# Recurrence phase: gating of the state readout split across the Vector, Scalar and GpSimd engines, with double-buffered gate factors and gated states

A Trainium2 kernel in raw Bass, reviewed for correctness before it was run.

## The reference

~~~python
import numpy as np
import jax
import jax.numpy as jnp
def _softmax(x, axis=-1):
    return jax.nn.softmax(x, axis=axis)
def _gelu(x):
    return jax.nn.gelu(x, approximate=True)
def _silu(x):
    return jax.nn.silu(x)
def _sigmoid(x):
    return jax.nn.sigmoid(x)
def _layernorm(x, axis=-1, eps=1e-05):
    m = jnp.mean(x, axis=axis, keepdims=True)
    v = jnp.var(x, axis=axis, keepdims=True)
    return (x - m) / jnp.sqrt(v + eps)
def _scatter_add(tgt, idx, src, axis=0):
    return tgt.at[idx].add(src)
def _segment_sum(src, seg, n):
    return jax.ops.segment_sum(src, seg, n)
kernel_name = 'mk_perceiver_d1_seqx_r2_a12592'
def setup_inputs(seed: int=0):
    np.random.seed(seed)
    _w = jnp.asarray
    def _rec_inputs():
        import jax
        import jax.numpy as jnp
        _rk = jax.random.key(seed)
        x = 7.22e-05 + 1 * jax.random.normal(jax.random.fold_in(_rk, 1), (32, 32, 512), jnp.float32)
        _lenS = 32 - jax.random.randint(jax.random.fold_in(_rk, 7), (32,), 0, max(1, 32 // 4) + 1, jnp.int32)
        _lenS2 = 257 - jax.random.randint(jax.random.fold_in(_rk, 8), (32,), 0, max(1, 257 // 4) + 1, jnp.int32)
        _ctx_768P = jax.random.normal(jax.random.fold_in(_rk, 11), (32, 16, 384), jnp.float32)
        _ctx_768c = jax.random.dirichlet(jax.random.fold_in(_rk, 511), 0.3 * jnp.ones((16,), jnp.float32), (32, 257))
        _ctx_768t = jnp.einsum('bsk,bkd->bsd', _ctx_768c, _ctx_768P)
        _ctx_768t = _ctx_768t * jax.lax.rsqrt(jnp.mean(jnp.square(_ctx_768t)) + 1e-12) * 0.953939
        ctx_768 = 2.09791e-05 + 1.00001 * (_ctx_768t + 0.3 * jax.random.normal(jax.random.fold_in(_rk, 611), (32, 257, 384), jnp.float32))
        _validS = jnp.arange(32)[None, :] < _lenS[:, None]
        _validS2 = jnp.arange(257)[None, :] < _lenS2[:, None]
        _causal = jnp.tril(jnp.ones((32, 32), dtype=bool))
        mask_BxS_bk0 = jnp.logical_not(jnp.broadcast_to(_validS[:, :], (32, 32)))
        return (x, ctx_768, mask_BxS_bk0)
    x, ctx_768, mask_BxS_bk0 = _rec_inputs()
    def _L0_xattn_setup():
        import jax, jax.numpy as jnp
        import numpy as np
        NUM_HEADS = 16
        key = jax.random.key(seed)
        k1, k2, k3, k4, k5 = jax.random.split(key, 5)
        B, N, C = (4, 1024, 512)
        N2, Cy = (512, 384)
        x = jax.random.normal(k1, (B, N, C), dtype=jnp.float32)
        y = jax.random.normal(k2, (B, N2, Cy), dtype=jnp.float32)
        pad_mask = jax.random.randint(k3, (B, N), 0, 2).astype(jnp.bool_)
        Wq = jax.random.normal(k4, (C, C), dtype=jnp.float32) * C ** (-0.5)
        Wkv = jax.random.normal(k5, (2 * C, Cy), dtype=jnp.float32) * Cy ** (-0.5)
        return {'x': x, 'y': y, 'pad_mask': pad_mask, 'Wq': Wq, 'Wkv': Wkv}
    _L0_xattn_all = _L0_xattn_setup()
    _L0_xattn_in = {k: v for k, v in _L0_xattn_all.items() if k in ('Wq', 'Wkv')}
    del _L0_xattn_all
    def _L0_attn_setup():
        import jax, jax.numpy as jnp
        import numpy as np
        B, L, D, H, DK, DV = (2, 512, 512, 16, 64, 64)
        EPS = 1e-05
        def _silu(x):
            return x * jax.nn.sigmoid(x)
        key = jax.random.key(seed)
        ks = jax.random.split(key, 16)
        w = lambda k, shp: jax.random.normal(k, shp, dtype=jnp.float32) * 0.02
        return {'hidden_states': jax.random.normal(ks[0], (B, L, D), jnp.float32), 'Wq': w(ks[1], (D, H * DK)), 'bq': jnp.zeros((H * DK,), jnp.float32), 'Wk': w(ks[2], (D, H * DK)), 'bk': jnp.zeros((H * DK,), jnp.float32), 'Wv': w(ks[3], (D, H * DV)), 'bv': jnp.zeros((H * DV,), jnp.float32), 'Wb': w(ks[4], (D, H)), 'bb': jnp.zeros((H,), jnp.float32), 'Wfd': w(ks[5], (D, H)), 'bfd': jnp.zeros((H,), jnp.float32), 'fast_decay_bias': jnp.full((H,), -1.0, jnp.float32), 'Wsd': w(ks[6], (D, H)), 'bsd': jnp.zeros((H,), jnp.float32), 'slow_decay_bias': jnp.full((H,), 2.0, jnp.float32), 'Wfg': w(ks[7], (D, H)), 'bfg': jnp.zeros((H,), jnp.float32), 'Wsg': w(ks[8], (D, H)), 'bsg': jnp.zeros((H,), jnp.float32), 'Wg': w(ks[9], (D, H * DV)), 'bg': jnp.zeros((H * DV,), jnp.float32), 'onorm_w': jnp.ones((DV,), jnp.float32), 'Wo': w(ks[10], (H * DV, D)), 'bo': jnp.zeros((D,), jnp.float32), 'resonance_flux': jnp.float32(0.05)}
    _L0_attn_all = _L0_attn_setup()
    _L0_attn_in = {k: v for k, v in _L0_attn_all.items() if k in ('Wq', 'bq', 'Wk', 'bk', 'Wv', 'bv', 'Wb', 'bb', 'Wfd', 'bfd', 'fast_decay_bias', 'Wsd', 'bsd', 'slow_decay_bias', 'Wfg', 'bfg', 'Wsg', 'bsg', 'Wg', 'bg', 'onorm_w', 'Wo', 'bo', 'resonance_flux')}
    del _L0_attn_all
    def _L0_ffn_setup():
        import jax, jax.numpy as jnp
        import numpy as np
        NUM_EXPERTS = 8
        TOP_K = 2
        B, T, D, F = (4, 1024, 512, 1408)
        key = jax.random.key(seed)
        ks = jax.random.split(key, 5)
        return {'x': jax.random.normal(ks[0], (B, T, D), dtype=jnp.float32), 'router_w': jax.random.normal(ks[1], (D, NUM_EXPERTS), dtype=jnp.float32) * 0.02, 'gate_proj': jax.random.normal(ks[2], (NUM_EXPERTS, D, F), dtype=jnp.float32) * 0.02, 'up_proj': jax.random.normal(ks[3], (NUM_EXPERTS, D, F), dtype=jnp.float32) * 0.02, 'down_proj': jax.random.normal(ks[4], (NUM_EXPERTS, F, D), dtype=jnp.float32) * 0.02}
    _L0_ffn_all = _L0_ffn_setup()
    _L0_ffn_in = {k: v for k, v in _L0_ffn_all.items() if k in ('router_w', 'gate_proj', 'up_proj', 'down_proj')}
    del _L0_ffn_all
    return {'x': x, 'ctx_768': ctx_768, 'mask_BxS_bk0': mask_BxS_bk0, 'L0_xattn_Wq': _L0_xattn_in['Wq'], 'L0_xattn_Wkv': _L0_xattn_in['Wkv'], 'L0_attn_Wq': _L0_attn_in['Wq'], 'L0_attn_bq': _L0_attn_in['bq'], 'L0_attn_Wk': _L0_attn_in['Wk'], 'L0_attn_bk': _L0_attn_in['bk'], 'L0_attn_Wv': _L0_attn_in['Wv'], 'L0_attn_bv': _L0_attn_in['bv'], 'L0_attn_Wb': _L0_attn_in['Wb'], 'L0_attn_bb': _L0_attn_in['bb'], 'L0_attn_Wfd': _L0_attn_in['Wfd'], 'L0_attn_bfd': _L0_attn_in['bfd'], 'L0_attn_fast_decay_bias': _L0_attn_in['fast_decay_bias'], 'L0_attn_Wsd': _L0_attn_in['Wsd'], 'L0_attn_bsd': _L0_attn_in['bsd'], 'L0_attn_slow_decay_bias': _L0_attn_in['slow_decay_bias'], 'L0_attn_Wfg': _L0_attn_in['Wfg'], 'L0_attn_bfg': _L0_attn_in['bfg'], 'L0_attn_Wsg': _L0_attn_in['Wsg'], 'L0_attn_bsg': _L0_attn_in['bsg'], 'L0_attn_Wg': _L0_attn_in['Wg'], 'L0_attn_bg': _L0_attn_in['bg'], 'L0_attn_onorm_w': _L0_attn_in['onorm_w'], 'L0_attn_Wo': _L0_attn_in['Wo'], 'L0_attn_bo': _L0_attn_in['bo'], 'L0_attn_resonance_flux': _L0_attn_in['resonance_flux'], 'L0_ffn_router_w': _L0_ffn_in['router_w'], 'L0_ffn_gate_proj': _L0_ffn_in['gate_proj'], 'L0_ffn_up_proj': _L0_ffn_in['up_proj'], 'L0_ffn_down_proj': _L0_ffn_in['down_proj']}
def reference(x, ctx_768, mask_BxS_bk0, L0_xattn_Wq, L0_xattn_Wkv, L0_attn_Wq, L0_attn_bq, L0_attn_Wk, L0_attn_bk, L0_attn_Wv, L0_attn_bv, L0_attn_Wb, L0_attn_bb, L0_attn_Wfd, L0_attn_bfd, L0_attn_fast_decay_bias, L0_attn_Wsd, L0_attn_bsd, L0_attn_slow_decay_bias, L0_attn_Wfg, L0_attn_bfg, L0_attn_Wsg, L0_attn_bsg, L0_attn_Wg, L0_attn_bg, L0_attn_onorm_w, L0_attn_Wo, L0_attn_bo, L0_attn_resonance_flux, L0_ffn_router_w, L0_ffn_gate_proj, L0_ffn_up_proj, L0_ffn_down_proj):
    import jax
    import jax.numpy as jnp
    def _L0_xattn_ref(x, y, pad_mask, Wq, Wkv):
        import jax, jax.numpy as jnp
        import numpy as np
        NUM_HEADS = 16
        B, N, C = x.shape
        N2 = y.shape[1]
        H = NUM_HEADS
        d = C // H
        scale = d ** (-0.5)
        q = (x @ Wq.T).reshape(B, N, H, d).transpose(0, 2, 1, 3)
        kv = (y @ Wkv.T).reshape(B, N2, 2, H, d).transpose(2, 0, 3, 1, 4)
        k, v = (kv[0], kv[1])
        attn = jnp.einsum('bhnd,bhmd->bhnm', q * scale, k)
        attn = jnp.where(pad_mask[:, None, :, None], attn, jnp.float32(-1000000000.0))
        attn = jax.nn.softmax(attn, axis=-1)
        out = jnp.einsum('bhnm,bhmd->bhnd', attn, v)
        return out.transpose(0, 2, 1, 3).reshape(B, N, C)
    def _L0_attn_ref(hidden_states, Wq, bq, Wk, bk, Wv, bv, Wb, bb, Wfd, bfd, fast_decay_bias, Wsd, bsd, slow_decay_bias, Wfg, bfg, Wsg, bsg, Wg, bg, onorm_w, Wo, bo, resonance_flux):
        import jax, jax.numpy as jnp
        import numpy as np
        B, L, D, H, DK, DV = (2, 512, 512, 16, 64, 64)
        EPS = 1e-05
        def _silu(x):
            return x * jax.nn.sigmoid(x)
        Bn, Ln, Dn = hidden_states.shape
        hs = hidden_states
        q = _silu(hs @ Wq + bq).reshape(Bn, Ln, H, DK).transpose(0, 2, 1, 3)
        k = _silu(hs @ Wk + bk).reshape(Bn, Ln, H, DK).transpose(0, 2, 1, 3)
        v = _silu(hs @ Wv + bv).reshape(Bn, Ln, H, DV).transpose(0, 2, 1, 3)
        beta = jax.nn.sigmoid(hs @ Wb + bb).transpose(0, 2, 1)
        fd = jax.nn.sigmoid(hs @ Wfd + bfd + fast_decay_bias).transpose(0, 2, 1)
        sd = jax.nn.sigmoid(hs @ Wsd + bsd + slow_decay_bias).transpose(0, 2, 1)
        fg = jax.nn.sigmoid(hs @ Wfg + bfg).transpose(0, 2, 1)
        sg = jax.nn.sigmoid(hs @ Wsg + bsg).transpose(0, 2, 1)
        q = q * jax.lax.rsqrt(jnp.sum(q * q, axis=-1, keepdims=True) + 1e-06)
        k = k * jax.lax.rsqrt(jnp.sum(k * k, axis=-1, keepdims=True) + 1e-06)
        xs = (q.transpose(2, 0, 1, 3), k.transpose(2, 0, 1, 3), v.transpose(2, 0, 1, 3), beta.transpose(2, 0, 1), fd.transpose(2, 0, 1), sd.transpose(2, 0, 1), fg.transpose(2, 0, 1), sg.transpose(2, 0, 1))
        S0 = jnp.zeros((Bn, H, DK, DV), hs.dtype)
        rf = resonance_flux
        def _cap(S):
            n = jnp.sqrt(jnp.sum(S * S, axis=(-2, -1), keepdims=True))
            return S / jnp.maximum(1.0, n / float(DK))
        def step(carry, x):
            S_f, S_s = carry
            qt, kt, vt, bt, fdt, sdt, fgt, sgt = x
            S_f = fdt[..., None, None] * S_f
            S_s = sdt[..., None, None] * S_s
            err_f = vt - jnp.einsum('bhk,bhkv->bhv', kt, S_f)
            err_s = vt - jnp.einsum('bhk,bhkv->bhv', kt, S_s)
            bkt = bt[..., None, None] * kt[..., :, None]
            S_f = S_f + bkt * err_f[..., None, :]
            S_s = S_s + bkt * err_s[..., None, :]
            S_fc = _cap(S_f + rf * S_s)
            S_sc = _cap(S_s + rf * S_f)
            ot = fgt[..., None] * jnp.einsum('bhk,bhkv->bhv', qt, S_fc) + sgt[..., None] * jnp.einsum('bhk,bhkv->bhv', qt, S_sc)
            return ((S_fc, S_sc), ot)
        _, o = jax.lax.scan(step, (S0, S0), xs)
        o = o.transpose(1, 0, 2, 3)
        g = (hs @ Wg + bg).reshape(Bn, Ln, H, DV)
        o = o * jax.lax.rsqrt(jnp.mean(o * o, axis=-1, keepdims=True) + EPS)
        o = o * onorm_w * _silu(g)
        o = o.reshape(Bn, Ln, H * DV) @ Wo + bo
        return o
    def _L0_ffn_ref(x, router_w, gate_proj, up_proj, down_proj):
        import jax, jax.numpy as jnp
        import numpy as np
        NUM_EXPERTS = 8
        TOP_K = 2
        B, T, D, F = (4, 1024, 512, 1408)
        scores = jnp.einsum('btd,de->bte', x, router_w).astype(jnp.float32)
        probs = jax.nn.softmax(scores, axis=-1)
        routing_weights, routing_idx = jax.lax.top_k(probs, TOP_K)
        routing_weights = (routing_weights / jnp.sum(routing_weights, axis=-1, keepdims=True)).astype(x.dtype)
        one_hot = jax.nn.one_hot(routing_idx, NUM_EXPERTS, dtype=x.dtype)
        expert_w = jnp.einsum('btke,btk->bte', one_hot, routing_weights)
        dispatched = jnp.einsum('btd,btke->bted', x, one_hot)
        gate = jnp.einsum('bted,edf->btef', dispatched, gate_proj)
        up = jnp.einsum('bted,edf->btef', dispatched, up_proj)
        acts = jax.nn.silu(gate) * up
        expert_out = jnp.einsum('btef,efd->bted', acts, down_proj)
        return jnp.einsum('bted,bte->btd', expert_out, expert_w)
    x = x + _L0_xattn_ref(_layernorm(x, axis=-1), ctx_768, mask_BxS_bk0, L0_xattn_Wq, L0_xattn_Wkv)
    x = x + _L0_attn_ref(_layernorm(x, axis=-1), L0_attn_Wq, L0_attn_bq, L0_attn_Wk, L0_attn_bk, L0_attn_Wv, L0_attn_bv, L0_attn_Wb, L0_attn_bb, L0_attn_Wfd, L0_attn_bfd, L0_attn_fast_decay_bias, L0_attn_Wsd, L0_attn_bsd, L0_attn_slow_decay_bias, L0_attn_Wfg, L0_attn_bfg, L0_attn_Wsg, L0_attn_bsg, L0_attn_Wg, L0_attn_bg, L0_attn_onorm_w, L0_attn_Wo, L0_attn_bo, L0_attn_resonance_flux)
    x = x + _L0_ffn_ref(_layernorm(x, axis=-1), L0_ffn_router_w, L0_ffn_gate_proj, L0_ffn_up_proj, L0_ffn_down_proj)
    return x
_drawn_inputs = setup_inputs
def setup_inputs(seed=0):
    import zlib
    import numpy as np
    out = dict(_drawn_inputs(seed))
    spreads = {'L0_attn_bq': (0.0, 0.1),
     'L0_attn_bk': (0.0, 0.1),
     'L0_attn_bv': (0.0, 0.1),
     'L0_attn_bb': (0.0, 2.0),
     'L0_attn_bfd': (0.0, 2.0),
     'L0_attn_fast_decay_bias': (-1.0, 0.6),
     'L0_attn_bsd': (0.0, 2.0),
     'L0_attn_slow_decay_bias': (2.0, 0.6),
     'L0_attn_bfg': (0.0, 2.0),
     'L0_attn_bsg': (0.0, 2.0),
     'L0_attn_bg': (0.0, 0.1),
     'L0_attn_onorm_w': (1.0, 0.6),
     'L0_attn_bo': (0.0, 0.1)}
    factors = {'L0_attn_Wb': 2.87,
     'L0_attn_Wfd': 8.0,
     'L0_attn_Wsd': 4.966,
     'L0_attn_Wfg': 8.0,
     'L0_attn_Wsg': 8.0}
    for name, (base, spread) in spreads.items():
        noise = np.random.default_rng([zlib.crc32(name.encode()), seed]).standard_normal(out[name].shape)
        drawn = base * np.exp(spread * noise) if base else spread * noise
        out[name] = jnp.asarray(drawn.astype(out[name].dtype))
    for name, factor in factors.items():
        out[name] = (out[name] * factor).astype(out[name].dtype)
    return out
~~~

## The kernel before

This version passed the check below.

Parts that the change does not touch are left out, as marked.

~~~python
from contextlib import ExitStack, contextmanager
import concourse.bass as bass
from concourse import mybir
F32 = mybir.dt.float32
F32R = mybir.dt.float32r
U8 = mybir.dt.uint8
I32 = mybir.dt.int32
ALU = mybir.AluOpType
ACT = mybir.ActivationFunctionType
AX = mybir.AxisListType
P = 128
B, N, C = 32, 32, 512
TOK = B * N
NT = TOK // P
BT = P // N
KC = C // P
M, CY = 257, 384
KY = CY // P
HX, DX = 16, 32
HG = P // DX
H, DK = 16, 64
HC = H * DK // P
HALF = TOK // 2
TH = HALF // P
SG = B * H // P
BS = P // H
W = 8
NZ = 10
QT = BS * N
PSI = 8
PROD = 2 * SG * sum(W * min(x + W, N - 1) for x in range(0, N, W))
CAP_SCALE = 1.0 / DK ** 2
E, F = 8, 1408
FC = F // P
BLK = 256
RING = 4
NB = -(-F // BLK)
TILES = (2 * TOK + E * (P - 1)) // P
NG = 5
EPS = 1e-5
@contextmanager
def cleared_semaphores(nc):
    made = []
    def sem(name):
        made.append(nc.alloc_semaphore(name))
# ... lines 46 to 49 left out
class Chain:
    def __init__(self, eng, sem):
        self.eng, self.sem, self.n, self.base = eng, sem, 0, 0
    def mark(self, ins):
        self.n += 1
        ins.then_inc(self.sem, 1)
        return self.n
    def need(self, n):
        self.eng.wait_ge(self.sem, self.base + n)
    def link(self, ins):
        self.n += 1
        ins.then_inc(self.sem, 1)
        self.eng.wait_ge(self.sem, self.base + self.n)
def layer_norm(nc, tag, x_nat, xnT, ident, psum, row_scale=None, x_in=None, before=None, xn=None):
    with ExitStack() as ctx:
        sb = lambda name, shape: ctx.enter_context(nc.sbuf_tensor(tag + name, shape, F32))
        sem = lambda name: ctx.enter_context(nc.semaphore(tag + name))
# ... lines 67 to 72 left out
        with nc.Block() as block:
# ... lines 74 to 77 left out
            @block.gpsimd
            def _(pool):
                if "gpsimd" in b:
                    b["gpsimd"](pool)
            @block.vector
            def _(dve):
# ... lines 84 to 86 left out
                for t in range(NT):
                    if x_in is not None:
                        dve.wait_ge(x_in[t], 16)
                    ins = nc.vector.bn_stats(stats[:, t, :], x_nat[:, t, :])
                ch.link(ins)
                for t in range(NT):
                    ins = nc.vector.bn_aggr(mv[:, t, :], stats[:, t, :])
                ch.link(ins)
                nc.vector.tensor_scalar(var[:, :], mv[:, :, 1], EPS, None, ALU.add).then_inc(var_ready, 1)
                dve.wait_ge(std_ready, 1)
# ... lines 97 to 121 left out
def second_norm(nc, x_nat, xnT, stats, oT, ident, psum):
    with ExitStack() as ctx:
        sb = lambda name, shape: ctx.enter_context(nc.sbuf_tensor("n2_" + name, shape, F32))
        sem = lambda name: ctx.enter_context(nc.semaphore("n2_" + name))
# ... lines 126 to 129 left out
        RING = 4
        with nc.Block() as block:
# ... lines 132 to 144 left out
            def _(dve):
                link = Chain(dve, own).link
                for t in range(NT - 1):
                    ins = nc.vector.bn_aggr(mv[:, t, :], stats[:, t, :])
                dve.wait_ge(res_ready, 1)
                link(nc.vector.tensor_tensor(x_nat[:, NT - 1, :], x_nat[:, NT - 1, :], psum[7], ALU.add))
# ... lines 151 to 166 left out
def cross_attention(nc, d, ps, ident, x_nat, xnT, mask_scale, load_first_weights):
    with ExitStack() as ctx:
        sb = lambda name, shape: ctx.enter_context(nc.sbuf_tensor(name, shape, F32))
# ... lines 170 to 181 left out
        sbr = lambda name, shape: ctx.enter_context(nc.sbuf_tensor(name, shape, F32R))
        wkv_hi, wkv_lo = sbr("xa_wkv_hi", [P, KY, 2 * C]), sbr("xa_wkv_lo", [P, KY, 2 * C])
        ctx_hi, ctx_lo = ([sbr(f"ctx_{n}{s}", [P, KY, 2, M - 1]) for s in range(2)] for n in ("hi", "lo"))
        mask_u8 = ctx.enter_context(nc.sbuf_tensor("mask_u8", [P, NT], U8))
# ... lines 186 to 192 left out
        def load(sp):
# ... lines 194 to 199 left out
            load_context(sp, 0)
        def constants(pool):
            ones = nc.gpsimd.memset(ident[:, :], 0.0)
            ones.then_inc(consts, 1)
            pool.wait_ge(consts, 1)
            nc.gpsimd.affine_select(out=ident[:, :], in_=ident[:, :], compare_op=ALU.not_equal, fill=1.0, base=0,
                                    pattern=[[-1, P]], channel_multiplier=1).then_inc(consts, 1)
            nc.gpsimd.memset(block_mask[:, :, :], 0.0).then_inc(consts, 1)
            pool.wait_ge(consts, 3)
            for h in range(HG):
                nc.gpsimd.memset(block_mask[h * DX:(h + 1) * DX, h, :], 1.0).then_inc(consts, 1)
# ... lines 211 to 268 left out
def attend(nc, d, ps, ident, wkv_hi, wkv_lo, k_last, v_last, same_token, ctx_hi, ctx_lo, block_mask, qT, oT,
           load_context, split_hi, split_lo, ctx_in, hi_done, lo_done, x_nat, stats, load_first_weights):
    with ExitStack() as ctx:
        sb = lambda name, shape: ctx.enter_context(nc.sbuf_tensor(name, shape, F32))
# ... lines 273 to 498 left out
def project(nc, d, ps, ident, xnT, G, gt, phi, wz, rf, w_k, bias, wk_in):
    with ExitStack() as ctx:
        sb = lambda name, shape: ctx.enter_context(nc.sbuf_tensor(name, shape, F32))
        sem = lambda name: ctx.enter_context(nc.semaphore(name))
# ... lines 503 to 525 left out
        JOBS = 3 * HC + 1
        KQ_PAIRS, V_PAIRS = 4, 3
        PAIRS = 2 * (KQ_PAIRS + V_PAIRS)
        PJ_BANK = [0, 1, 7]
        SPLIT = 16
        def bc(ap, shape):
            return ap.to_broadcast([P] + shape)
        def kq_pair(t, j):
# ... lines 534 to 536 left out
        with nc.Block() as block:
            @block.sync
            def _(sp):
# ... lines 540 to 549 left out
                for q in range(SG):
# ... lines 551 to 564 left out
                    for i in range(BS):
                        b = q * BS + i
                        rows = slice(i * H, (i + 1) * H)
                        sp.dma_start(G[rows, q, :, 0:2, :].rearrange("h i e n -> h i (e n)"),
                                     d["gram_kq"][b * N:(b + 1) * N, :].rearrange("i (h e) -> h i e", h=H)).then_inc(loaded[q], 16)
                        sp.dma_start(gt[rows, q, :, :],
                                     d["gates"].rearrange("(g h) t -> h g t", h=H)[:, :, b * N:(b + 1) * N]).then_inc(loaded[q], 16)
                    for t in tiles:
# ... lines 573 to 587 left out
            @block.gpsimd
            def _(pool):
                nc.gpsimd.memset(g_bias2[:, :], 0.0).then_inc(zeroed, 1)
                nc.gpsimd.memset(head_cols[:, :, :], 0.0).then_inc(consts, 1)
                pool.wait_ge(consts, 1)
                for c in range(HC):
                    for a in range(2):
                        nc.gpsimd.memset(head_cols[a * DK:(a + 1) * DK, c, 2 * c + a:2 * c + a + 1], 1.0).then_inc(consts, 1)
                pool.wait_ge(consts, 1 + 2 * HC)
                nc.gpsimd.memset(half_low[:, :, :], 0.0).then_inc(masked, 1)
                pool.wait_ge(masked, 1)
                for x in range(W):
                    if x:
# ... lines 601 to 673 left out
            def take_kq(eng, copy, a, t, j):
# ... lines 675 to 679 left out
                for b in range(BT):
                    rows = slice(b * N, (b + 1) * N)
                    ins = copy(gram[t % 2][rows, 2 * j:2 * j + 2, a, :, :], bank[rows, :, :, b, :])
                ins.then_inc(pair_dve if a == 0 else pair_act, 1)
            def take_v(eng, copy, a, t, j):
                m = v_pair(t, j)
# ... lines 686 to 695 left out
                for b in range(BT):
                    rows = slice(b * N, (b + 1) * N)
                    ins = copy(gram_v[t % 2][rows, j * 4:(j + 1) * 4, a, :], bank.rearrange("p (i b n) -> p i b n", i=4, b=BT)[rows, :, b, :])
                ins.then_inc(used, 1)
            @block.scalar
            def _(act):
# ... lines 702 to 740 left out
            def _(dve):
# ... lines 742 to 764 left out
                def norms(g):
                    dve.wait_ge(loaded[g], 16 * 2 * BS)
                    ts(rkq[:, 0, :], diag(g, 0), 1e-6, None, ALU.add)
                    ts(rkq[:, 1, :], gt[:, g, NG, :], 1e-6, None, ALU.add).then_inc(root_ready, 1)
                def diag(g, e):
                    flat = G[:, g, :, :, :].rearrange("p i e n -> p (i e n)")
                    return flat[:, e * N:e * N + (N - 1) * (3 * N + 1) + 1:3 * N + 1]
                def prepare(g):
                    beta, rk, rq = gt[:, g, 0, :], rkq[:, 0, :], rkq[:, 1, :]
                    dve.wait_ge(root_done, g + 1)
                    link(nc.vector.reciprocal(rkq[:, :, :], inv[:, :, :]))
                    link(tt(rho[:, :], beta, rk, ALU.mult))
                    link(tt(bk2[:, :], rho[:, :], rk, ALU.mult))
                    for x in range(0, N, W):
                        tt(bk[:, x:x + W, 0:x + W], G[:, g, x:x + W, 0, 0:x + W], bc(bk2[:, x:x + W, None], [W, x + W]), ALU.mult)
                    link(tt(kap[:, :], bk2[:, :], beta, ALU.mult))
                    link(tt(kap[:, :], kap[:, :], diag(g, 0), ALU.mult))
# ... lines 782 to 786 left out
                    link(tt(tmp[:, :], tmp[:, :], rk, ALU.mult))
                    nc.vector.tensor_copy(cf[:, :, 2:6], bc(tmp[:, :, None], [N, 4]))
                    for x in range(6, 9):
                        ts(cf[:, :, x], beta, 0.0, 1.0, ALU.mult, ALU.add)
                    for x in range(2):
                        nc.vector.tensor_copy(phi[:, x, g, :], rho[:, :])
                        link(tt(gt[:, g, 3 + x, :], gt[:, g, 3 + x, :], rq, ALU.mult))
                def with_values(g):
                    dve.wait_ge(v_loaded[g], 16 * BS)
                    dve.wait_ge(masked, 2 * W)
                    link(tt(cf[:, :, 9], kap[:, :], diag(g, 2), ALU.mult))
                    for x in range(0, N, W):
                        vv = G[:, g, x:x + W, 2, x:x + W]
                        tt(vv, vv, half_low[:, :, :], ALU.mult)
                    link(tt(wz[:, g, :, :, :], bc(cf[:, :, None, :], [N, 3, NZ]), bc(mix[:, None, :, :], [N, 3, NZ]), ALU.mult))
                def solve(g, steps):
                    ready = [None, None]
                    for i in steps:
# ... lines 805 to 810 left out
                        for e, lo, part in parts:
                            if ready[e]:
                                need(ready[e])
                            made[e] = mark(tt(part, bc(bk[:, i, 0:i][:, :, None], [i, N - lo]), bc(G[:, g, i, e, lo:N][:, None, :], [i, N - lo]), ALU.mult))
                        for e, lo, part in parts:
                            need(made[e])
# ... lines 817 to 825 left out
                    if q >= 2:
                        with_values(q - 2)
                    if q:
                        prepare(q - 1)
                        solve(q - 1, first)
                    dve.wait_ge(qq_mm, (q + 1) * HC)
                    if q:
                        dve.wait_ge(gates_out, 32 * q)
                    nc.vector.tensor_copy(qq[:, :], ps[6][0:H, 0:QT]).then_inc(qq_used, 1)
                    for t in (2 * q, 2 * q + 1):
                        for j in range(KQ_PAIRS):
                            take_kq(dve, nc.vector.tensor_copy, 0, t, j)
                    if q:
                        solve(q - 1, rest)
                    for t in (2 * q, 2 * q + 1):
                        for j in range(V_PAIRS):
                            take_v(dve, nc.vector.tensor_copy, 0, t, j)
                norms(SG - 1)
                with_values(SG - 2)
                prepare(SG - 1)
                solve(SG - 1, range(N - 1, 0, -1))
                with_values(SG - 1)
def recurrence(nc, d, ps, xnT, G, gt, phi, wz, rf, gate, wg, wo_in):
    with ExitStack() as ctx:
        sb = lambda name, shape: ctx.enter_context(nc.sbuf_tensor(name, shape, F32))
        sem = lambda name: ctx.enter_context(nc.semaphore(name))
        bg, ones = sb("bg_row", [1, HC, P]), sb("ones_row", [1, P])
        outw = sb("r_outw", [P, SG, N, N])
        blank = outw[:, 0, 0:C // N, :].rearrange("p j t -> p (j t)")
        prod = sb("r_prod", [P, PROD])
        z, zz, n2 = sb("r_z", [P, NZ, SG]), sb("r_zz", [P, SG, 3, NZ]), sb("r_n2", [P, 3, SG])
        pr, vp = [sb(f"r_pr{i}", [P, 2, SG, N]) for i in range(2)], sb("r_vp", [P, 2, SG, N])
        zr, sc = sb("r_zr", [P, 4, SG]), sb("r_sc", [P, 6, SG])
        dots = sb("r_dots", [P, 2, 2, SG, N])
        psi = [sb(f"r_psi{i}", [P, 2, SG, N]) for i in range(PSI)]
        cap = [sb(f"r_cap{i}", [P, 2, SG]) for i in range(PSI)]
        nm, root = sb("r_nm", [P, 2, SG]), sb("r_root", [P, 2, SG])
        cg, outs, outsum = sb("r_cg", [P, 2, SG]), sb("r_outs", [P, 2, SG, N]), sb("r_outsum", [P, SG, N])
        own, zeroed, psi_ready, out_done, stored = sem("r_own2"), sem("r_zeroed"), sem("r_psir"), sem("r_outd"), sem("r_stored")
        nm_ready, root_ready, blank_out = sem("r_nmr"), sem("r_rootr"), sem("r_blank_out")
        g_in, g_done, g_used, blocks_zero = sem("g_in"), sem("g_done"), sem("g_used"), sem("blocks_zero")
        POOL_STEPS = 4
        LATE = 8
        def bc(ap, shape):
            return ap.to_broadcast([P] + shape)
        with nc.Block() as block:
            @block.sync
            def _(sp):
                sp.dma_start(wg[:, :, :], d["Wg"].rearrange("(k p) n -> p k n", p=P)).then_inc(g_in, 16)
                for c in range(HC):
                    sp.dma_start(bg[:, c, :], d["bg"].rearrange("p c -> c p")[c:c + 1, :],
                                 allow_slow_non_contiguous=True).then_inc(g_in, 16)
                sp.wait_ge(zeroed, 4)
                sp.dma_start(d["x_slots"].rearrange("(s p) c -> p s c", p=P),
                             blank[:, None, :].to_broadcast([P, TILES, C])).then_inc(blank_out, 16)
                sp.dma_start(d["y_slots"][(TILES - 1) * P:TILES * P, :], blank).then_inc(blank_out, 16)
                sp.wait_ge(blank_out, 32)
                sp.wait_ge(g_done, 2 * NT)
                sp.dma_start(wg[:, :, :].rearrange("p k n -> p (k n)").rearrange("p (c n) -> p c n", c=HC),
                             d["Wo"].rearrange("(c p) n -> p c n", p=P)).then_inc(wo_in, 16)
                sp.wait_ge(out_done, N * POOL_STEPS)
                for s in range(SG):
                    sp.dma_start(d["outw"][s * P:(s + 1) * P, :], outw[:, s, :, :].rearrange("p j t -> p (j t)")).then_inc(stored, 16)
                sp.wait_ge(stored, 16 * SG)
                sp.wait_ge(blocks_zero, 1)
            @block.gpsimd
            def _(pool):
                nc.gpsimd.memset(z[:, 0:NZ - 1, :], 0.0).then_inc(zeroed, 1)
                nc.gpsimd.memset(z[:, NZ - 1:NZ, :], 1.0).then_inc(zeroed, 1)
                nc.gpsimd.memset(ones[:, :], 1.0).then_inc(zeroed, 1)
                nc.gpsimd.memset(outw[:, :, :, :], 0.0).then_inc(zeroed, 1)
                pool.wait_ge(zeroed, 4)
                pool.wait_ge(blank_out, 32)
                for t in range(N):
                    u, m, n = t % PSI, t + 1, t * POOL_STEPS
                    if t == N - 3:
                        pool.wait_ge(g_done, 2 * NT)
                        nc.gpsimd.memset(xnT[:, :, :], 0.0).then_inc(blocks_zero, 1)
                    pool.wait_ge(psi_ready, t + 1)
                    nc.gpsimd.tensor_tensor(cg[:, :, :], cap[u][:, :, :], gt[:, :, 3:5, t].rearrange("p s e -> p e s"),
                                            ALU.mult).then_inc(out_done, 1)
                    pool.wait_ge(out_done, n + 1)
                    nc.gpsimd.tensor_tensor(outs[:, :, :, 0:m], psi[u][:, :, :, 0:m], bc(cg[:, :, :, None], [2, SG, m]),
                                            ALU.mult).then_inc(out_done, 1)
                    pool.wait_ge(out_done, n + 2)
                    nc.gpsimd.tensor_tensor(outsum[:, :, 0:m], outs[:, 0, :, 0:m], outs[:, 1, :, 0:m], ALU.add).then_inc(out_done, 1)
                    pool.wait_ge(out_done, n + 3)
                    nc.gpsimd.tensor_tensor(outw[:, :, 0:m, t], outsum[:, :, 0:m], G[:, :, 0:m, 1, t], ALU.mult).then_inc(out_done, 1)
            @block.tensor
            def _(pe):
                pe.wait_ge(g_in, 16 * (HC + 1))
                pe.wait_ge(zeroed, 3)
                for n in range(2 * NT):
                    t, hf = n // 2, n % 2
                    if n >= 8:
                        pe.wait_ge(g_used, n - 7)
                    for k in range(KC):
                        pe.matmul(ps[n % 8], xnT[:, k, t * P:(t + 1) * P], wg[:, k, hf * 512:(hf + 1) * 512], start=(k == 0), stop=False)
                    pe.matmul(ps[n % 8], ones[:, :], bg[:, hf * 4:(hf + 1) * 4, :].rearrange("o c p -> o (c p)"),
                              start=False, stop=True).then_inc(g_done, 1)
            @block.scalar
            def _(act):
                for t in range(N):
                    act.wait_ge(nm_ready, t + 1)
                    nc.scalar.activation(root[:, :, :], nm[:, :, :], ACT.Sqrt).then_inc(root_ready, 1)
                    n = t - LATE
                    if 0 <= n < 2 * NT:
                        act.wait_ge(g_done, n + 1)
                        nc.scalar.copy(gate[:, n // 2, (n % 2) * 8:(n % 2 + 1) * 8, :].rearrange("p h k -> p (h k)"), ps[n % 8]).then_inc(g_used, 1)
                act.wait_ge(g_used, 2 * NT)
                for t in range(NT):
                    rows = gate[:, t, :, :].rearrange("p h k -> p (h k)")
                    nc.scalar.activation(rows, rows, ACT.Silu)
            @block.vector
            def _(dve):
                ch = Chain(dve, own)
                mark, need = ch.mark, ch.need
                tt, ts, red = nc.vector.tensor_tensor, nc.vector.tensor_scalar, nc.vector.tensor_reduce
                stt = nc.vector.scalar_tensor_tensor
                rf1 = rf[:, 0:1]
                dve.wait_ge(zeroed, 2)
                def spread_states(t):
                    u, m = t % PSI, t + 1
                    if t >= PSI:
                        dve.wait_ge(out_done, (t - PSI + 1) * POOL_STEPS)
                    stt(psi[u][:, 0, :, 0:m], phi[:, 1, :, 0:m], rf1, phi[:, 0, :, 0:m], ALU.mult, ALU.add)
                    return mark(stt(psi[u][:, 1, :, 0:m], phi[:, 0, :, 0:m], rf1, phi[:, 1, :, 0:m], ALU.mult, ALU.add))
                def weights(t):
                    return mark(tt(pr[t % 2][:, :, :, 0:t], psi[(t - 1) % PSI][:, :, :, 0:t], bc(G[:, None, :, 0:t, 0, t], [2, SG, t]), ALU.mult))
                need(spread_states(0))
                pr_ready = weights(1)
                z_ready = dots_ready = None
                for t in range(N):
                    u, m, nxt = t % PSI, t + 1, t + 1
                    rows, parts, at = [], [], 0
                    if nxt < N:
                        need(pr_ready)
                        rows = [(x, min(x + W, nxt + 1), min(x + W, nxt)) for x in range(0, nxt + 1, W)]
                        for lo, hi, cols in rows:
                            size = 2 * SG * (hi - lo) * cols
                            parts.append(prod[:, at:at + size].rearrange("p (a s i j) -> p a s i j", a=2, s=SG, i=hi - lo))
                            at += size
                    def products(x, a):
                        if x < len(rows):
                            lo, hi, cols = rows[x]
                            ins = tt(parts[x][:, a], G[:, :, lo:hi, 2, 0:cols], bc(pr[nxt % 2][:, a, :, None, 0:cols], [SG, hi - lo, cols]), ALU.mult)
                            return mark(ins)
                    def sums(x):
                        if x < len(rows):
                            lo, hi, cols = rows[x]
                            need(made[x])
                            return mark(red(vp[:, :, :, lo:hi].rearrange("p a s i -> p (a s) i"),
                                            parts[x].rearrange("p a s i j -> p (a s) i j"), AX.X, ALU.add))
                        return summed
                    made = [None] * 4
                    if dots_ready is not None:
                        need(dots_ready)
                        raw = mark(red(zr[:, :, :], dots[:, :, :, :, 0:t].rearrange("p a b s t -> p (a b) s t"), AX.X, ALU.add))
                        products(0, 0)
                        need(raw)
                        z_ready = mark(tt(z[:, 2:6, :], zr[:, :, :], sc[:, 2:6, :], ALU.mult))
                    else:
                        products(0, 0)
                    made[0] = products(0, 1)
                    if z_ready is not None:
                        need(z_ready)
                    terms = mark(tt(zz[:, :, :, :], wz[:, :, t, :, :],
                                    bc(z[:, :, :].rearrange("p k s -> p s k")[:, :, None, :], [SG, 3, NZ]), ALU.mult))
                    products(1, 0)
                    need(terms)
                    norms = mark(red(n2[:, :, :].rearrange("p r s -> p s r"), zz[:, :, :, :], AX.X, ALU.add))
                    made[1] = products(1, 1)
                    need(norms)
                    ts(nm[:, :, :], n2[:, 0:3:2, :], 0.0, None, ALU.max).then_inc(nm_ready, 1)
                    products(2, 0)
                    made[2] = products(2, 1)
                    products(3, 0)
                    made[3] = products(3, 1)
                    summed = None
                    summed = sums(0)
                    dve.wait_ge(root_ready, t + 1)
                    root_kept = mark(ts(root[:, :, :], root[:, :, :], 1.0, None, ALU.max))
                    summed = sums(1)
                    need(root_kept)
                    nc.vector.reciprocal(cap[u][:, :, :], root[:, :, :]).then_inc(psi_ready, 1)
                    if nxt == N:
                        break
                    summed = sums(2)
                    dve.wait_ge(psi_ready, t + 1)
                    cd_ready = mark(tt(sc[:, 0:2, :], cap[u][:, :, :], gt[:, :, 1:3, nxt].rearrange("p s e -> p e s"), ALU.mult))
                    summed = sums(3)
                    need(cd_ready)
                    phi_ready = mark(tt(phi[:, :, :, 0:m], psi[u][:, :, :, 0:m], bc(sc[:, 0:2, :, None], [2, SG, m]), ALU.mult))
                    pairs = mark(tt(sc[:, 2:6, :].rearrange("p (a b) s -> p a b s", a=2), bc(sc[:, 0:2, None, :], [2, 2, SG]),
                                    bc(sc[:, None, 0:2, :], [2, 2, SG]), ALU.mult))
                    need(summed)
                    for a in range(2):
                        dots_ready = mark(tt(dots[:, a, :, :, 0:nxt], vp[:, :, :, 0:nxt], bc(pr[nxt % 2][:, a, None, :, 0:nxt], [2, SG, nxt]), ALU.mult))
                    need(phi_ready)
                    psi_done = spread_states(nxt)
                    need(pairs)
                    tt(z[:, 0:2, :], vp[:, :, :, nxt], sc[:, 0:2, :], ALU.mult)
                    tt(z[:, 6:8, :], n2[:, 0:2, :], sc[:, 2:4, :], ALU.mult)
                    z_ready = mark(tt(z[:, 8:9, :], n2[:, 2:3, :], sc[:, 5:6, :], ALU.mult))
                    if nxt + 1 < N:
                        need(psi_done)
                        pr_ready = weights(nxt + 1)
def outputs(nc, d, ps, ident, x_nat, gate, wo, wo_in, outw, spare):
    with ExitStack() as ctx:
        sb = lambda name, shape: ctx.enter_context(nc.sbuf_tensor(name, shape, F32))
        sem = lambda name: ctx.enter_context(nc.semaphore(name))
        w_norm, bo, eps = sb("w_norm", [P, 1]), sb("bo", [P, C]), sb("o_eps", [P, 1])
        v_row = [sb(f"o_v{s}", [P, H, DK]) for s in range(2)]
        o_sq = spare[:, 0:H * DK].rearrange("p (h k) -> p h k", h=H)
        o_g = [spare[:, (s + 1) * H * DK:(s + 2) * H * DK].rearrange("p (h k) -> p h k", h=H) for s in range(2)]
        sbr = lambda name, shape: ctx.enter_context(nc.sbuf_tensor(name, shape, F32R))
        wo_hi, wo_lo = sbr("wo_hi", [P, HC, C]), sbr("wo_lo", [P, HC, C])
        oT_hi, oT_lo = ([sbr(f"o_gT_{n}{s}", [P, HC, P]) for s in range(2)] for n in ("hi", "lo"))
        wo_split, oT_low = sem("wo_split"), sem("oT_low")
        ss, rms, inv = sb("o_ss", [P, H]), sb("o_rms", [P, H]), [sb(f"o_inv{s}", [P, H]) for s in range(2)]
        w_in, t_in = sem("ow_in"), [sem(f"ot_in{s}") for s in range(2)]
        consts, x_bias = sem("o_consts"), sem("x_bias")
        o_done, o_squared, o_gated, ss_done, rms_done, inv_done, normed = (
            sem("oo_done"), sem("o_squared"), sem("o_gated"), sem("ss_done"), sem("rms_done"), sem("oinv_done"), sem("normed"))
        turned, oT_done, y_done, y_used = sem("o_turned"), sem("oT_done"), sem("y_done"), sem("y_used")
        W_IN = 16 * 3
        O_BANK, T_BANK, Y_BANK = 0, 4, 6
        with nc.Block() as block:
# ... lines 1054 to 1068 left out
            @block.gpsimd
            def _(pool):
                nc.gpsimd.memset(eps[:, :], EPS).then_inc(consts, 1)
            @block.tensor
# ... lines 1073 to 1113 left out
            def _(act):
# ... lines 1115 to 1125 left out
                def take_turned(t):
                    if t >= 2:
                        act.wait_ge(y_done, t - 1)
                    for x in range(2):
                        act.wait_ge(turned, 2 * t + x + 1)
                        nc.scalar.activation(oT_hi[t % 2][:, 4 * x:4 * x + 4, :].rearrange("p c n -> p (c n)"), ps[T_BANK + x], ACT.Copy,
                                             scale=w_norm[:, 0:1]).then_inc(oT_done, 1)
                for t in range(NT):
                    square(t)
                    act.wait_ge(ss_done, t + 1)
                    if t:
                        act.wait_ge(inv_done, t)
                    nc.scalar.activation(rms[:, :], ss[:, :], ACT.Sqrt, scale=1.0 / DK, bias=eps[:, 0:1]).then_inc(rms_done, 1)
                    take_turned(t)
            @block.vector
# ... lines 1141 to 1182 left out
def delta_rule(nc, d, ps, ident, x_nat, xnT, w_k, bias, wk_in):
    with nc.sbuf_tensor("r_gram", [P, SG, N, 3, N], F32) as G, nc.sbuf_tensor("r_gates", [P, SG, NG + 1, N], F32) as gt, \
            nc.sbuf_tensor("r_phi", [P, 2, SG, N], F32) as phi, nc.sbuf_tensor("r_wz", [P, SG, N, 3, NZ], F32) as wz, \
            nc.sbuf_tensor("r_rf", [P, 1], F32) as rf, nc.semaphore("wo_in") as wo_in:
        project(nc, d, ps, ident, xnT, G, gt, phi, wz, rf, w_k, bias, wk_in)
        with nc.sbuf_tensor("o_gate", [P, NT, H, DK], F32) as gate:
            recurrence(nc, d, ps, xnT, G, gt, phi, wz, rf, gate, w_k, wo_in)
            outputs(nc, d, ps, ident, x_nat, gate, w_k[:, :, :].rearrange("p k n -> p (k n)").rearrange("p (c n) -> p c n", c=HC), wo_in,
                    [xnT[:, 2 * s:2 * s + 2, :].rearrange("p k n -> p (k n)").rearrange("p (h n) -> p h n", h=H) for s in range(2)],
                    G[:, :, :, :, :].rearrange("p s i e n -> p (s i e n)"))
SCRATCH = {"gram_kq": (TOK, H * 2 * N), "gram_v": (TOK, H * N), "gates": ((NG + 1) * H, TOK),
           "outw": (B * H, N * N), "v_rows": (TOK, H * DK),
           "x_slots": (TILES * P, C), "y_slots": (TILES * P, C)}
AHEAD = 5
# ... lines 1197 to 1211 left out
def route(nc, d, ps, xn3, xnT, weight, slot, slot_f, slot_w, tile_expert, column, hot, scattered, load_weights):
    with ExitStack() as ctx:
        sb = lambda name, shape: ctx.enter_context(nc.sbuf_tensor(name, shape, F32))
        sem = lambda name: ctx.enter_context(nc.semaphore(name))
# ... lines 1216 to 1232 left out
        N_CONSTS = 4 + E + NT + (E - 1) + TILES
        with nc.Block() as block:
# ... lines 1235 to 1238 left out
            @block.gpsimd
            def _(pool):
                nc.gpsimd.memset(ones_m[:, :], 1.0).then_inc(consts, 1)
                nc.gpsimd.memset(lower8[:, :, :], 0.0).then_inc(consts, 1)
                pool.wait_ge(consts, 2)
                nc.gpsimd.affine_select(out=before_m[:, :], in_=ones_m[:, :], compare_op=ALU.is_gt, fill=0.0, base=0,
                                        pattern=[[1, P]], channel_multiplier=-1).then_inc(consts, 1)
# ... lines 1246 to 1252 left out
                for x in range(TILES):
                    nc.gpsimd.memset(tile_no[:, x:x + 1], float(x)).then_inc(consts, 1)
                pool.wait_ge(slots_known, 1)
                for n in range(AHEAD):
                    scatter(nc, d, xn3, slot, n).then_inc(scattered, 16)
# ... lines 1258 to 1276 left out
            def _(dve):
# ... lines 1278 to 1319 left out
                for r, into in enumerate((hot, hot2)):
                    ins = tt(into[:, :, :], slot_f[:, r, :][:, :, None].to_broadcast([P, NT, P]),
                             column[:, None, :].to_broadcast([P, NT, P]), ALU.is_equal)
                link(ins)
                tt(hot[:, :, :], hot[:, :, :], hot2[:, :, :], ALU.add)
                link(tt(seen[:, :, :], start[:, None, 1:E].to_broadcast([P, TILES, E - 1]),
# ... lines 1326 to 1333 left out
def experts(nc, d, ps, ident, x_nat, xn3, slot, slot_f, slot_w, tile_expert, column, hot, scattered, w_gu, w_d, gu_in, d_in, out):
    with ExitStack() as ctx:
        sb = lambda name, shape, dt=F32: ctx.enter_context(nc.sbuf_tensor(name, shape, dt))
        sem = lambda name: ctx.enter_context(nc.semaphore(name))
# ... lines 1338 to 1353 left out
        y_out, y_in = [sem(f"y_out{i}") for i in range(2)], [sem(f"y_in{t}") for t in range(NT)]
        summed, stored = sem("summed"), sem("stored")
        GU_BANK, H_BANK, X_BANK, Y_BANK = 0, 3, 5, 6
        STEPS = TILES * NB
        TURN_AT = 4
        width = lambda b: min(BLK, F - b * BLK)
        groups = weight_groups()
        with nc.Block() as block:
# ... lines 1362 to 1520 left out
            @block.gpsimd
            def _(pool):
                for n in range(AHEAD, 2 * NT):
                    scatter(nc, d, xn3, slot, n).then_inc(scattered, 16)
                pool.wait_ge(scattered, 16 * 2 * NT)
                pool.wait_ge(x_turned, 1)
                pool.wait_ge(y_out[0], 16 * (TILES // 2))
                pool.wait_ge(y_out[1], 16 * (TILES // 2))
                for t in range(NT):
                    if t >= NT // 2:
                        pool.wait_ge(summed, 2 * (t - NT // 2 + 1))
                    for r in range(2):
                        nc.gpsimd.indirect_dma_start(
# ... lines 1534 to 1536 left out
            def _(dve):
# ... lines 1538 to 1552 left out
                def places():
                    link(nc.vector.tensor_scalar(rel[:, :, :], slot_f[:, :, :], -float((TILES - 1) * P), None, ALU.add))
                    for r, into in enumerate((place, hot2)):
                        for t in range(NT):
                            ins = nc.vector.tensor_scalar(into[:, t, :], column[:, :], rel[:, r, t:t + 1], slot_w[:, r, t:t + 1],
                                                          ALU.is_equal, ALU.mult)
                    link(ins)
                    nc.vector.tensor_tensor(place[:, :, :], place[:, :, :], hot2[:, :, :], ALU.add).then_inc(place_done, 1)
                def gather_sum(t):
                    dve.wait_ge(y_in[t], 32)
                    for r in range(2):
                        nc.vector.scalar_tensor_tensor(x_nat[:, t, :], yg[r][t], slot_w[:, r, t:t + 1], x_nat[:, t, :],
                                                       ALU.mult, ALU.add).then_inc(summed, 1)
                        dve.wait_ge(summed, 2 * t + r + 1)
                for n in range(3):
                    split_gate_up(n)
# ... lines 1569 to 1590 left out
def perceiver_layer(nc, d, out):
    with ExitStack() as ctx:
        sb = lambda name, shape, dt=F32: ctx.enter_context(nc.sbuf_tensor(name, shape, dt))
        ps = [ctx.enter_context(nc.psum_tensor(f"bank{i}", [P, 512], F32))[:, :] for i in range(8)]
# ... lines 1595 to 1602 left out
        with nc.sbuf_tensor("xnT", [P, KC, TOK], F32) as xnT, nc.sbuf_tensor("w_kg", [P, KC, H * DK], F32) as w_kg, \
                nc.sbuf_tensor("p_bias", [P, 3, HC], F32) as bias, nc.semaphore("pw_ink") as wk_in:
# ... lines 1605 to 1610 left out
        with nc.sbuf_tensor("xn3", [P, NT, C], F32) as xn3, nc.sbuf_tensor("hot", [P, NT, P], F32) as hot, \
                nc.sbuf_tensor("w_gu", [P, KC, 2, F], F32) as w_gu, nc.sbuf_tensor("w_d", [P, FC, C], F32) as w_d:
            scattered = ctx.enter_context(nc.semaphore("scattered"))
            gu_in, d_in = ([ctx.enter_context(nc.semaphore(f"{n}_in{g}")) for g in range(len(weight_groups()))] for n in ("gu", "d"))
            with nc.sbuf_tensor("xnT3", [P, KC, TOK], F32) as xnT:
# ... lines 1616 to 1619 left out
def kernel(**inputs):
# ... lines 1621 to 1644 left out
    d = {k: nc.dram_tensor("in_" + k, v.shape, mybir.dt.from_np(v.dtype), kind="ExternalInput").ap()
         for k, v in arrays.items()}
    for name, shape in SCRATCH.items():
        d[name] = nc.dram_tensor("scratch_" + name, shape, F32, kind="Internal").ap()
    out = nc.dram_tensor("out", (B, N, C), F32, kind="ExternalOutput").ap()
# ... lines 1650 to 1653 left out
~~~

## The change

The readout of each recurrence step used to run as four dependent GpSimd operations. The change computes the gate factor `cg` on the Vector engine right after `cap`, and scales the states on the Scalar engine with `ACT.Copy` and a per-partition scale. GpSimd keeps only the sum over the two states and the product with the Gram column. `cg` and `outs` get two buffers each, and the semaphores `cg_ready` and `states_gated` carry the hand-offs, so the GpSimd chain per step is half as long.

~~~diff
--- before.py
+++ after.py
@@ -859,13 +859,14 @@
         dots = sb("r_dots", [P, 2, 2, SG, N])
         psi = [sb(f"r_psi{i}", [P, 2, SG, N]) for i in range(PSI)]
         cap = [sb(f"r_cap{i}", [P, 2, SG]) for i in range(PSI)]
         nm, root = sb("r_nm", [P, 2, SG]), sb("r_root", [P, 2, SG])
-        cg, outs, outsum = sb("r_cg", [P, 2, SG]), sb("r_outs", [P, 2, SG, N]), sb("r_outsum", [P, SG, N])
+        cg, outs = [sb(f"r_cg{i}", [P, 2, SG]) for i in range(2)], [sb(f"r_outs{i}", [P, 2, SG, N]) for i in range(2)]
+        outsum, cg_ready, states_gated = sb("r_outsum", [P, SG, N]), sem("r_cgr"), sem("r_gated")
         own, zeroed, psi_ready, out_done, stored = sem("r_own2"), sem("r_zeroed"), sem("r_psir"), sem("r_outd"), sem("r_stored")
         nm_ready, root_ready, blank_out = sem("r_nmr"), sem("r_rootr"), sem("r_blank_out")
         g_in, g_done, g_used, blocks_zero = sem("g_in"), sem("g_done"), sem("g_used"), sem("blocks_zero")
-        POOL_STEPS = 4
+        POOL_STEPS = 2
         LATE = 8
         def bc(ap, shape):
             return ap.to_broadcast([P] + shape)
         with nc.Block() as block:
@@ -900,17 +901,11 @@
                     u, m, n = t % PSI, t + 1, t * POOL_STEPS
                     if t == N - 3:
                         pool.wait_ge(g_done, 2 * NT)
                         nc.gpsimd.memset(xnT[:, :, :], 0.0).then_inc(blocks_zero, 1)
-                    pool.wait_ge(psi_ready, t + 1)
-                    nc.gpsimd.tensor_tensor(cg[:, :, :], cap[u][:, :, :], gt[:, :, 3:5, t].rearrange("p s e -> p e s"),
-                                            ALU.mult).then_inc(out_done, 1)
+                    pool.wait_ge(states_gated, t + 1)
+                    nc.gpsimd.tensor_tensor(outsum[:, :, 0:m], outs[t % 2][:, 0, :, 0:m], outs[t % 2][:, 1, :, 0:m], ALU.add).then_inc(out_done, 1)
                     pool.wait_ge(out_done, n + 1)
-                    nc.gpsimd.tensor_tensor(outs[:, :, :, 0:m], psi[u][:, :, :, 0:m], bc(cg[:, :, :, None], [2, SG, m]),
-                                            ALU.mult).then_inc(out_done, 1)
-                    pool.wait_ge(out_done, n + 2)
-                    nc.gpsimd.tensor_tensor(outsum[:, :, 0:m], outs[:, 0, :, 0:m], outs[:, 1, :, 0:m], ALU.add).then_inc(out_done, 1)
-                    pool.wait_ge(out_done, n + 3)
                     nc.gpsimd.tensor_tensor(outw[:, :, 0:m, t], outsum[:, :, 0:m], G[:, :, 0:m, 1, t], ALU.mult).then_inc(out_done, 1)
             @block.tensor
             def _(pe):
                 pe.wait_ge(g_in, 16 * (HC + 1))
@@ -924,11 +919,21 @@
                     pe.matmul(ps[n % 8], ones[:, :], bg[:, hf * 4:(hf + 1) * 4, :].rearrange("o c p -> o (c p)"),
                               start=False, stop=True).then_inc(g_done, 1)
             @block.scalar
             def _(act):
+                def gate_states(t):
+                    act.wait_ge(cg_ready, t + 1)
+                    if t >= 2:
+                        act.wait_ge(out_done, (t - 1) * POOL_STEPS)
+                    for e in range(2):
+                        for s in range(SG):
+                            ins = nc.scalar.activation(outs[t % 2][:, e, s, 0:t + 1], psi[t % PSI][:, e, s, 0:t + 1], ACT.Copy,
+                                                       scale=cg[t % 2][:, e, s:s + 1])
+                    ins.then_inc(states_gated, 1)
                 for t in range(N):
                     act.wait_ge(nm_ready, t + 1)
                     nc.scalar.activation(root[:, :, :], nm[:, :, :], ACT.Sqrt).then_inc(root_ready, 1)
+                    gate_states(t)
                     n = t - LATE
                     if 0 <= n < 2 * NT:
                         act.wait_ge(g_done, n + 1)
                         nc.scalar.copy(gate[:, n // 2, (n % 2) * 8:(n % 2 + 1) * 8, :].rearrange("p h k -> p (h k)"), ps[n % 8]).then_inc(g_used, 1)
@@ -1007,12 +1012,15 @@
                     root_kept = mark(ts(root[:, :, :], root[:, :, :], 1.0, None, ALU.max))
                     summed = sums(1)
                     need(root_kept)
                     nc.vector.reciprocal(cap[u][:, :, :], root[:, :, :]).then_inc(psi_ready, 1)
+                    summed = sums(2)
+                    dve.wait_ge(psi_ready, t + 1)
+                    if t >= 2:
+                        dve.wait_ge(states_gated, t - 1)
+                    tt(cg[t % 2][:, :, :], cap[u][:, :, :], gt[:, :, 3:5, t].rearrange("p s e -> p e s"), ALU.mult).then_inc(cg_ready, 1)
                     if nxt == N:
                         break
-                    summed = sums(2)
-                    dve.wait_ge(psi_ready, t + 1)
                     cd_ready = mark(tt(sc[:, 0:2, :], cap[u][:, :, :], gt[:, :, 1:3, nxt].rearrange("p s e -> p e s"), ALU.mult))
                     summed = sums(3)
                     need(cd_ready)
                     phi_ready = mark(tt(phi[:, :, :, 0:m], psi[u][:, :, :, 0:m], bc(sc[:, 0:2, :, None], [2, SG, m]), ALU.mult))
~~~

## The check

The check is the build for the chip, then a run in the instruction-level simulator with its race detector on. The run must end, and the outputs must be finite and agree with the reference within bounds. The ways it can end:

A. it passes
B. a data race: two accesses to the same memory (SBUF, PSUM or DRAM) that nothing orders, a PSUM bank conflict among them
C. a semaphore race: a wait that different increments can meet, or an increment or clear that is not ordered with a wait and can change what the wait sees
D. deadlock or hang: instructions wait on each other for ever, whether the build finds the cycle, the simulator stops, or the run times out
E. NaN or inf turns up in an output or on the way
F. wrong values: finite, but they differ from the reference by more than the check allows
G. a read of memory that was never written or still holds another tile's data, or an access out of bounds
H. the build refuses the kernel: no space, an operand or instruction that the hardware rules do not allow, or a check of the builder such as low-precision accumulation
I. the chip stops the program with an error

## The review, before the run

Constants: N=32, SG=4, PSI=8, NT=8, and POOL_STEPS is now 2.

**`cg[t % 2]`.** The Vector engine writes it and ACT reads it as a scale.
- RAW: `act.wait_ge(cg_ready, t + 1)`, with one increment per trip.
- WAR: `dve.wait_ge(states_gated, t - 1)` for t>=2. ACT's step t-2 raises the count to exactly t-1.
- The input `cap[u]` is ordered by `dve.wait_ge(psi_ready, t + 1)`, which now stands before the `break`, so the last trip also computes `cg`. There `rows` is empty and `sums(2)` just returns `summed`.

**`outs[t % 2]`.** ACT writes it with eight activations and GpSimd reads it.
- Only the last activation increments `states_gated`. The unchanged `take_kq` signals a group of copies the same way.
- WAR: `act.wait_ge(out_done, (t - 1) * POOL_STEPS)` is 2(t-1), the value after GpSimd finishes step t-2.

**`psi[t % PSI]`.** The reader is now ACT instead of GpSimd.
- `spread_states(t)` precedes `cg_ready` of step t on the Vector queue, and an own-semaphore wait lies between them.
- Before slot reuse, `dve.wait_ge(out_done, (t - PSI + 1) * POOL_STEPS)` covers GpSimd step t-8, which itself waited on `states_gated`. The Vector engine has also waited on `states_gated` directly for a later step.
- `cap` no longer has a reader on another engine.

**Counts.** `out_done` rises by 2 in each of 32 trips, so `sp.wait_ge(out_done, N * POOL_STEPS)` sees exactly 64. `pool.wait_ge(out_done, n + 1)` with n=2t needs all 2t+1 increments issued so far. `cg_ready` and `states_gated` both end at 32 and both are waited to 32. Each semaphore has one incrementing engine. An `out_done` increment of the next step can follow the last one without a wait, but the old code had the same pattern at its step boundary.

**Deadlock.**
- ACT step t raises `root_ready` before waiting on `cg_ready`, and the Vector engine needs only `root_ready` of that step to produce `cg`.
- The Vector engine's wait on ACT step t-2 leads back to GpSimd step t-4, which is older work.
- GpSimd's `g_done` wait at t=29 needs 16 matmul groups. The last needs `g_used` 8, which ACT reaches at t=15.
- The early `blank_out` wait depends only on `zeroed` and DMAs. No cycle was found.

**`outsum`: the place that deserves the least trust.** It keeps a single buffer. Formerly `pool.wait_ge(out_done, n + 2)` stood before its write, which also proved that the previous step's `outw` operation had finished reading it. Now only `states_gated` is waited, so the write at step t follows the read at step t-1 with GpSimd program order alone.

Both operations cover the same partitions. The Trainium skill's GPSIMD Engine Reference says a core starts the next instruction once it finishes its share of the previous one, and warns only about partitions owned by a different core. The hazard is therefore closed on the chip, or likely so by that page. A detector that demands a completion semaphore even for a same-engine write after read would report it. The existing waits between overlapping GpSimd memsets (`block_mask`, `head_cols`) leave that possibility open. The true RAW into `outw` keeps its wait.

**Shapes and values.** `psi[..., 0:t + 1]` is exactly the range `spread_states` wrote, and GpSimd reads exactly `0:m` of `outs`. The scale `cg[t % 2][:, e, s:s + 1]` is [P, 1] fp32. `ACT.Copy` with a pointer scale already appears in `take_turned`. The arithmetic remains three fp32 multiplies and a sum. Copy sits in every activation table set, so the Sqrt table is not displaced.

**Space.** The change adds 1024+32 bytes per partition. The visible tensors live in this phase total about 209.5 KB against roughly 213 KB usable (the Trainium skill, SBUF page). That is tight, but the unseen tensors appear small. No new PSUM bank is touched.

Chances: A 0.63, B 0.24, C 0.02, D 0.02, E 0.01, F 0.02, G 0.01, H 0.04, I 0.01.

Forecast: A

## The result

The version failed with a data race.

~~~text
RaceCondition: Single-core race (core 0)
WRITE(r_outsum) without proper synchronization with prior op READ(r_outsum) which is Pool instruction #53, but this WRITE is only synchronized with Pool instructions through #52.
Prior Instruction I-5290 :  PL TensorTensor wait:S[r_outd]>=1 out=[dt.float32@r_outw_set:[[4096, 128], [1024, 4]]] in=[dt.float32@r_outsum_set:[[128, 128], [32, 4]], dt.float32@r_gram_set+32:[[12288, 128], [3072, 4]]] op=AluOpType.mult  update:S[r_outd]++1
Current Instruction I-5292 :  PL TensorTensor wait:S[r_gated]>=2 out=[dt.float32@r_outsum_set:[[128, 128], [32, 4], [1, 2]]] in=[dt.float32@r_outs1_set:[[256, 128], [32, 4], [1, 2]], dt.float32@r_outs1_set+128:[[256, 128], [32, 4], [1, 2]]] op=AluOpType.add  update:S[r_outd]++1
~~~

## The repair

A later version passed the same check. Against the failing version:

~~~diff
--- before.py
+++ after.py
@@ -897,18 +897,20 @@
                 nc.gpsimd.memset(outw[:, :, :, :], 0.0).then_inc(zeroed, 1)
                 pool.wait_ge(zeroed, 4)
                 pool.wait_ge(blank_out, 32)
                 for t in range(N):
                     u, m, n = t % PSI, t + 1, t * POOL_STEPS
                     if t == N - 3:
                         pool.wait_ge(g_done, 2 * NT)
                         nc.gpsimd.memset(xnT[:, :, :], 0.0).then_inc(blocks_zero, 1)
                     pool.wait_ge(states_gated, t + 1)
+                    if t:
+                        pool.wait_ge(out_done, n)
                     nc.gpsimd.tensor_tensor(outsum[:, :, 0:m], outs[t % 2][:, 0, :, 0:m], outs[t % 2][:, 1, :, 0:m], ALU.add).then_inc(out_done, 1)
                     pool.wait_ge(out_done, n + 1)
                     nc.gpsimd.tensor_tensor(outw[:, :, 0:m, t], outsum[:, :, 0:m], G[:, :, 0:m, 1, t], ALU.mult).then_inc(out_done, 1)
             @block.tensor
             def _(pe):
                 pe.wait_ge(g_in, 16 * (HC + 1))
                 pe.wait_ge(zeroed, 3)
                 for n in range(2 * NT):
                     t, hf = n // 2, n % 2
~~~

## Why

The fault is in the GpSimd loop, at the boundary between two trips. `outsum` has one buffer. In each trip the add writes it and the product `outw[:, :, 0:m, t]` reads it. In the failing version only `pool.wait_ge(states_gated, t + 1)` stands before the add. Nothing there proves that the previous trip's product has completed.

The message can be tied to trips by counting.
- The prior instruction waits for `S[r_outd]>=1`. That is `pool.wait_ge(out_done, n + 1)` with n = 0, so it is the product of trip 0.
- The current instruction waits for `S[r_gated]>=2`, which is `t + 1` with t = 1. It reads `r_outs1_set` (`outs[1 % 2]`) and has a last dimension of 2, which is m = 2. It is the add of trip 1.
- The detector says that this write is synchronized with Pool "only through #52", while the read is #53. This fits the wait inside trip 0, which proves the add of trip 0 and nothing after it.

In general, when the add of trip t issues, GpSimd's last `out_done` wait was for 2(t-1)+1 = 2t-1. The product of trip t-1 supplies increment 2t. The known count is one short.

The wait on `states_gated` does not fill the gap. In trip 1 `gate_states` skips its `out_done` wait. From t = 2 on, ACT waits for `(t - 1) * POOL_STEPS`, which reaches only as far as the product of trip t-2. By reading, the gap is there in every trip from t = 1. The detector printed only the first case.

The earlier version had the ordering as a side effect. With four operations per trip, the waits for 4t+1 and 4t+2 stood before the write of `outsum`, and either count contains all 4t increments of the earlier trips. The waits were there for the reads of `cg` and `outs`. When those two operations moved to the Vector and Scalar engines, the waits went with them, and the write-after-read on `outsum` lost its only ordering by a wait.

The repair adds `if t:` and `pool.wait_ge(out_done, n)` before the add. With n = 2t, and exactly 2t increments of `out_done` issued by GpSimd up to that point, the wait can be met only when every earlier add and product of this loop has completed, the product of trip t-1 included. This is a real ordering and not just a change that hides the access from the detector. The `if t:` only skips a wait for zero. The later version passed the same check with this single addition.

The rest of the change needed no mending: the repair leaves it untouched and that version passes. This covers the two buffers of `cg` and `outs`, the eight activations with one increment on the last, the moved `sums(2)` and `psi_ready` wait, and `POOL_STEPS = 2`.

Two buffers for `outsum` should also close the gap: the write of trip t would then meet a read from trip t-2, which the wait for 2t-1 already covers. Not run.

The evidence does not settle how the tool numbers Pool instructions; the reading of #52 as trip 0's add rests on code order and the wait value.

## On a chip

Harm on a chip is unlikely by what is shown, and was not run there. The Trainium skill's GPSIMD Engine Reference says that each core starts the next instruction when it has finished its own share of the last, and warns of stale reads only where a different core wrote the partitions. Here the product and the next add cover the same 128 partitions, so each core would read its part of `outsum` before it overwrites it.

## The review in hindsight

The review named the cause and chose another letter. It called `outsum` the least trusted place, said that it keeps a single buffer, pointed to the vanished `pool.wait_ge(out_done, n + 2)`, and saw that the write at step t follows the read at step t-1 "with GpSimd program order alone". That is the reported race.

The step that went wrong is not "The hazard is therefore closed on the chip" as a remark about the chip, but letting it weigh towards forecast A. The check is a simulator run with a race detector, so an argument about how a core works through its share does not decide it. The review then left it open whether the detector accepts program order on one engine.

The code gave strong hints. In the passing version the old GpSimd loop never overwrote `outsum` without a wait that covered its last reader. The Vector loop does likewise for write-after-read on its own engine: `need(raw)` covers the read of `dots` before it is rewritten, and `need(summed)` covers the reads of `prod` before the next trip's products. With no visible write-after-read left to queue order, the one place that did so deserved the larger chance.

The remark that "the old code had the same pattern at its step boundary" holds for the semaphore count only. The operation at that old boundary wrote `cg`, not `outsum`, so it gives no precedent for the memory hazard.

## What to carry to other kernels

When operations leave an engine's chain, list every hazard that the removed waits covered, not only the one they were placed for. For each single-buffered tile that remains, count the semaphore value proven before its next write and compare it with the increment of its last reader; here it was 2t-1 against 2t. This simulator's race detector reported a write-after-read between two GpSimd instructions with no wait between them that proved the read complete, so program order on GpSimd was not enough to pass it.
